# A change to a kernel

A Trainium2 kernel in Tile. Each change is traced through the code before it is run; then its result is given, and at the end why.

## The inputs

The reference program's inputs, by name, type and shape:

~~~text
x: float32 [1250, 512]
src: int32 [40000]
dst: int32 [40000]
L0_gnn_W_self: float32 [512, 512]
L0_gnn_W_neigh: float32 [512, 512]
L0_gnn_b: float32 [512]
L0_ffn_Wr_sp: float32 [512, 8]
L0_ffn_br_sp: float32 [8]
L0_ffn_Wr_fq: float32 [512, 8]
L0_ffn_br_fq: float32 [8]
L0_ffn_Ws1: float32 [512, 256]
L0_ffn_bs1: float32 [256]
L0_ffn_Ws2: float32 [256, 512]
L0_ffn_bs2: float32 [512]
L0_ffn_W1_sp: float32 [8, 512, 256]
L0_ffn_b1_sp: float32 [8, 256]
L0_ffn_W2_sp: float32 [8, 256, 512]
L0_ffn_b2_sp: float32 [8, 512]
L0_ffn_W1_fq: float32 [8, 512, 256]
L0_ffn_b1_fq: float32 [8, 256]
L0_ffn_W2_fq: float32 [8, 256, 512]
L0_ffn_b2_fq: float32 [8, 512]
L1_gnn_Wk: float32 [512, 256]
L1_gnn_bk: float32 [256]
L1_gnn_Wq: float32 [512, 256]
L1_gnn_bq: float32 [256]
L1_gnn_Wv: float32 [512, 256]
L1_gnn_bv: float32 [256]
L1_gnn_Wa: float32 [256, 512]
L1_gnn_ba: float32 [512]
L1_gnn_Wf: float32 [512, 512]
L1_gnn_bf: float32 [512]
L1_ffn_W_gate: float32 [512, 8]
L1_ffn_b_gate: float32 [8]
L1_ffn_W_thr: float32 [512, 1]
L1_ffn_b_thr: float32 [1]
L1_ffn_W_exp: float32 [8, 512, 512]
L1_ffn_b_exp: float32 [8, 512]
~~~

## The kernel

This version passes the check below. Parts that the changes do not touch are left out, as marked.

~~~python
from contextlib import ExitStack
import concourse.bass as bass
import concourse.tile as tile
from concourse import mybir
from concourse.bass import ds
from concourse.masks import make_identity
from concourse._compat import with_exitstack
FP = mybir.dt.float32
FR = mybir.dt.float32r
HP = mybir.dt.float16
I32 = mybir.dt.int32
U16 = mybir.dt.uint16
AF = mybir.ActivationFunctionType
OP = mybir.AluOpType
# ... lines 15 to 18 left out
N = 1250
D = 512
E = 8
H = 8
DK = 32
NE = 40000
TP = 125
NT = N // TP
KD = D // 128
S = 2 * NT
OV = 2 * E
NB = OV + 16 + 2 * E
# ... lines 31 to 38 stand in the diff
EC = NE // TP
CW = 14
W = 44
NC = N + W
BEHIND = 1
NSTEP = 2 * KD + NT * (2 * KD + 1)
MAGIC = 1.5 * 2.0 ** 23
@with_exitstack
def kernel_body(ctx: ExitStack, tc: tile.TileContext, a: dict, out: bass.AP):
    nc = tc.nc
    PS = bass.MemoryType.PSUM
    const = ctx.enter_context(tc.tile_pool(name="const", bufs=1))
    persist = ctx.enter_context(tc.tile_pool(name="persist", bufs=1))
    dram = ctx.enter_context(tc.tile_pool(name="dram", bufs=1, space=bass.MemoryType.DRAM))
    stage = ctx.enter_context(tc.tile_pool(name="stage", bufs=2))
    small = ctx.enter_context(tc.tile_pool(name="small", bufs=3))
    xnp = ctx.enter_context(tc.tile_pool(name="xnp", bufs=2))
    def tok(i):
        return slice(i * TP, (i + 1) * TP)
    def wide(i):
        return slice(i * TP, i * TP + 128)
    def split(hi, lo, src, engine=nc.vector):
        nc.scalar.copy(hi, src)
        engine.tensor_tensor(lo, src, hi.bitcast(FP), OP.subtract)
    def fill(s, *parts):
        at, shapes = 0, []
        for m in parts:
# ... lines 66 to 68 left out
            shapes.append((at, k, c))
            at += k * c
        return s, shapes
    def fetch(stage, *parts):
        return fill(stage.tile([128, KD * D], FP, name="ws", tag="ws"), *parts)
    def halves(fetched, pool, which=None, first=0, by_pool=False):
        s, shapes = fetched
        r = []
        for q, (at, k, c) in enumerate(shapes):
            if which in (None, q):
                hi, lo = (pool.tile([128, k, c], FR, name=f"{n}{first + q}", tag=f"{n}{first + q}") for n in ("wh", "wl"))
                split(hi, lo, s[:, at:at + k * c].rearrange("p (k c) -> p k c", k=k), nc.gpsimd if by_pool else nc.vector)
                r.append((hi, lo))
        return r
    def mm3(ps, lhs, rhs, start=True, stop=True):
        n = len(lhs)
        for q, ((lh, ll), (rh, rl)) in enumerate(zip(lhs, rhs)):
            nc.tensor.matmul(ps, lh, rh, start=start and q == 0, stop=False)
            nc.tensor.matmul(ps, lh, rl, start=False, stop=False)
            nc.tensor.matmul(ps, ll, rh, start=False, stop=stop and q == n - 1)
# ... lines 89 to 95 left out
    kept = const.tile([TP, NT, 2], FP, name="kept")
    Ysd = dram.tile([NB * 128, D], FP, name="Ysd")
# ... lines 98 to 111 left out
    slot_i = const.tile([TP, S], I32, name="slot_i")
    gate = const.tile([TP, S], FP, name="gate")
# ... lines 114 to 118 left out
    def stats(i, keep=None):
        st = small.tile([TP, 6], FP, name="st")
        nc.vector.bn_stats(st, x[:, i, :])
        mv = small.tile([TP, 2], FP, name="mv")
        nc.vector.bn_aggr(mv, st)
        both = small.tile([TP, 2], FP, name="both") if keep is None else keep[:, i, :]
        rstd, shift = both[:, 0:1], both[:, 1:2]
        nc.scalar.activation(rstd, mv[:, 1:2], AF.Sqrt, bias=eps)
        nc.vector.reciprocal(rstd, rstd)
        nc.vector.scalar_tensor_tensor(shift, mv[:, 0:1], -1.0, rstd, op0=OP.mult, op1=OP.mult)
        return rstd, shift
    def normed(i, scales, by_vector=False, pool=None):
        xn = (pool or xnp).tile([TP, D], FP, name="xn")
        if by_vector:
            nc.vector.tensor_scalar(xn, x[:, i, :], scales[0], scales[1], op0=OP.mult, op1=OP.add)
            return xn
        nc.scalar.activation(xn, x[:, i, :], AF.Identity, bias=scales[1], scale=scales[0])
        return xn
    def transposed(hi, lo, src, psum):
        pt = psum.tile([128, KD, TP], FP, name="pt", tag="sm")
        for k in range(KD):
            nc.tensor.transpose(pt[:, k, :], src[:, k * 128:(k + 1) * 128], ident[:TP, :TP])
        split(hi, lo, pt)
# ... lines 142 to 156 left out
    def spread(i, rows, xt, psum):
        xn = normed(i, stats(i))
# ... lines 159 to 171 left out
    def routed(i, xt, psum):
# ... lines 173 to 176 left out
        q = slice(2 * i, 2 * i + 2)
        w = [TP, 2, E]
        nc.vector.tensor_tensor(lgt[:, q], p[:TP, :2 * E].rearrange("p (s e) -> p s e", s=2), br, OP.add)
        nc.vector.tensor_reduce(gate[:, q], lgt[:, q], AX.X, OP.max)
        nc.vector.tensor_tensor(dif[:, q], lgt[:, q], gate[:, q, None].to_broadcast(w), OP.subtract)
        nc.vector.tensor_scalar(lgt[:, q], dif[:, q], 0.0, -float(E), op0=OP.is_equal, op1=OP.mult)
        nc.vector.tensor_tensor(lgt[:, q], lgt[:, q], e_i[:, None, :].to_broadcast(w), OP.add)
        nc.vector.tensor_reduce(gate[:, q], lgt[:, q], AX.X, OP.min)
        nc.vector.tensor_tensor(O[:, i].rearrange("p (s e) -> p s e", s=2), lgt[:, q],
                                gate[:, q, None].to_broadcast(w), OP.is_equal)
        yield
    def sm(psum, name):
        return psum.tile([128, BANK], FP, name=name, tag="sm")
    regs = const.tile([1, NG * GC + 1], I32, name="regs")
    gctx = ExitStack()
    gp = gctx.enter_context(tc.tile_pool(name="gp", bufs=1))
    rot = gctx.enter_context(tc.tile_pool(name="rot", bufs=2))
    pre_ctx = ExitStack()
    pre = pre_ctx.enter_context(tc.tile_pool(name="pre", bufs=1))
    ids_i = pre.tile([NG, 2, GE], I32, name="ids_i")
    nc.sync.dma_start(ids_i[:, 1, :], a["dst"].rearrange("(g e) -> g e", e=GE))
    nc.scalar.dma_start(ids_i[:, 0, :], a["src"].rearrange("(g e) -> g e", e=GE))
    ci = pre.tile([TP, NT * CW], I32, name="ci")
    nc.gpsimd.iota(ci, pattern=[[1, NT * CW]], base=0, channel_multiplier=0)
    cj = gp.tile([TP, NT * CW, GC], HP, name="cj")
    nc.vector.tensor_copy(cj, ci[:, :, None].to_broadcast([TP, NT * CW, GC]))
    C = gp.tile([126, NT, NC], FR, name="C")
    Js = [gp.tile([TP, NT, W, GC], HP, name=f"J{q}") for q in range(4)]
    for J in Js:
        nc.scalar.mul(J.rearrange("p a b c -> p (a b c)"), eps.to_broadcast([TP, NT * W * GC]), 0.0)
    for i in range(NT):
        (nc.scalar if i % 2 else nc.sync).dma_start(x[:, i, :], a["x"][tok(i), :])
    fetched = [fetch(stage, a[n]) for n in ("W_neighT", "W_selfT")]
# ... lines 210 to 216 stand in the diff
        fl = pre.tile([NG, GC + 2], FP, name="fl")
        nc.vector.tensor_copy(fl[:, :1], dst4[:, 0, 0:1])
        nc.vector.tensor_scalar(fl[:, 1:GC], dst4[:, 1:, 0], fl[:, 0:1], None, op0=OP.subtract)
        nc.vector.tensor_reduce(fl[:, GC:GC + 1], ids_i[:, 1, :], AX.X, OP.max)
        dl = pre.tile([NG, GE], FP, name="dl")
        dl4 = dl.rearrange("g (c e) -> g c e", e=TP)
        nc.vector.tensor_tensor(dl4, dst4, dst4[:, :, 0:1].to_broadcast([NG, GC, TP]), OP.subtract)
        ext = pre.tile([NG, 4], FP, name="ext")
        nc.vector.tensor_reduce(ext[:, 0:1], dl, AX.X, OP.max)
# ... lines 226 to 233 left out
        pf = pss.tile([1, GC + 2, NG], FP, name="pf", tag="sm")
        for q in range(GC + 2):
            nc.tensor.transpose(pf[:, q, :], fl[:, q:q + 1], ident[:NG, :NG])
        frow = pre.tile([1, GC + 2, NG], FP, name="frow")
        nc.vector.tensor_copy(frow, pf)
# ... lines 239 to 248 left out
        hi = pre.tile([NG, GE], FP, name="hi")
        nc.vector.tensor_scalar(hi, ids_i[:, 0, :], 1.0 / TP, -0.496, op0=OP.mult, op1=OP.add)
        nc.vector.tensor_scalar(hi, hi, MAGIC, MAGIC, op0=OP.add, op1=OP.subtract)
        lo = pre.tile([NG, GE], FP, name="lo")
        nc.vector.scalar_tensor_tensor(lo, hi, -float(TP), ids_i[:, 0, :], op0=OP.mult, op1=OP.add)
        nc.vector.scalar_tensor_tensor(dl, hi, float(CW), dl, op0=OP.mult, op1=OP.add)
# ... lines 255 to 261 left out
        wp = ph.enter_context(tc.tile_pool(name="wp", bufs=2))
# ... lines 263 to 265 left out
        def prepared(i):
            xn = normed(i, stats(i))
# ... lines 268 to 273 left out
        def steps():
            ws = []
            for f in fetched:
                hi, lo = (wp.tile([128, KD, D], FR, name=n, tag=n) for n in ("wh", "wl"))
                for k in range(KD):
                    part = f[0][:, k * D:(k + 1) * D]
# ... lines 280 to 315 left out
        with tc.If(bad_v == 0) as cond:
            with ExitStack() as arm:
                with tc.tile_pool(name="oh", bufs=4) as oh, \
                        tc.tile_pool(name="psc", bufs=4, space=PS) as psc:
                    work = steps()
                    why = dict(min_val=0, skip_runtime_bounds_check_because="checked before the branch")
                    def load_regs(at, n, engines, most):
                        _, v = nc.values_load_multi_w_load_instructions(
# ... lines 324 to 333 left out
                    for g in range(NG):
                        if g % 16 == 15 and g // 16 < 4:
                            clear(g // 16)
                        if g % 4 == 0:
                            base = load_regs(g // 2, 2, [PE, ACT], N - 1)
                            based = load_regs(NG // 2 + g // 2, 2, [DVE], N - 1)
# ... lines 340 to 342 left out
                        nc.vector.tensor_tensor(
                            J[:, :, :CW, :], cj.rearrange("p (i d) c -> p i d c", d=CW),
                            cells[:, 0, g, None, None, :].to_broadcast(shape), OP.is_equal)
                        L = oh.tile([TP, TP, GC], HP, name="L")
                        nc.vector.tensor_tensor(
                            L, cj[:, :TP], cells[:, 1, g, None, :].to_broadcast([TP, TP, GC]), OP.is_equal)
                        pc = psc.tile([TP, NT, W], FP, name="pc")
# ... lines 350 to 354 left out
                        todo.append((g, pc, (base, based)[g % 2][g % 4 // 2]))
                        if len(todo) > BEHIND:
                            merge(*todo.pop(0))
                        for _ in range((g + 1) * NSTEP // NG - g * NSTEP // NG):
                            next(work, None)
                    for t in todo:
                        merge(*t)
                    for _ in work:
                        pass
                fill(fetched[1][0], a["L0_ffn_Ws1"], a["L0_ffn_Ws2"])
# ... lines 365 to 372 stand in the diff
                            ni = min(4, NT - i0)
                            pt = psct.tile([128, 4, 126], FR, name="ptc")
                            for i in range(ni):
                                nc.tensor.transpose(pt[:, i, :], C[:, i0 + i, wide(j)], identr[:126, :126])
                            nc.scalar.activation(
                                ct[:, i0 * TP:(i0 + ni) * TP].rearrange("p (i q) -> p i q", q=TP),
                                pt[:TP, :ni, :TP].bitcast(FP), AF.Copy, accum_out=degs[:, b:b + 1])
                        nc.sync.dma_start(CTd[j], ct)
                        deg = small.tile([TP, 1], FP, name="deg")
                        nc.vector.tensor_reduce(deg, degs, AX.X, OP.add)
                        pa = sm(pss, "pa")
                        for i in range(NT):
                            for q, xw in enumerate((XWh, XWl)):
                                nc.tensor.matmul(pa, C[:TP, i, wide(j)], xw[:, i, :],
                                                 start=(i + q == 0), stop=(i + q == NT))
                            if i == NT // 2 and len(todo) > 1:
                                next(todo.pop(0), None)
                        for t in todo:
                            next(t)
                        todo.append(finish(j, pa[:TP], deg))
                        if j < NT - 1:
                            next(todo[-1])
        with cond.Else():
            with ExitStack() as arm:
                cp = arm.enter_context(tc.tile_pool(name="scp", bufs=1))
                psc = arm.enter_context(tc.tile_pool(name="spsc", bufs=1, space=PS))
                for _ in steps():
# ... lines 400 to 405 left out
                for q, n in enumerate(("src", "dst")):
                    nc.sync.dma_start(ids2[:, q, :], a[n].rearrange("(p c) -> p c", p=TP))
                nc.vector.tensor_copy(ids, ids2)
                cols_i = ints[:, 2 * EC:2 * EC + N + 6]
                nc.gpsimd.iota(cols_i, pattern=[[1, N + 6]], base=0, channel_multiplier=0)
                nc.vector.tensor_copy(cols[:, :N + 6], cols_i)
                oh = arm.enter_context(tc.tile_pool(name="soh", bufs=2))
                for q in range(4):
                    clear(q)
                for j in range(NT):
                    pc = psc.tile([TP, 3, BANK], FP, name="spc")
                    for c in range(EC):
                        od = oh.tile([TP, TP], HP, name="od")
                        nc.vector.tensor_scalar(od, cols[:, tok(j)], ids[:, 1, c:c + 1], None, op0=OP.is_equal)
                        os_ = flats[c % 2][:, :N]
                        nc.vector.tensor_scalar(os_, cols[:, :N], ids[:, 0, c:c + 1], None, op0=OP.is_equal)
                        for b in range(3):
                            w = min(BANK, N - b * BANK)
# ... lines 424 to 432 stand in the diff
                    pa = sm(pss, "spa")
                    for i in range(NT):
                        pt = sm(pss, "sptc")
                        both = xnp.tile([TP, D], FP, name="both", tag="xn")
                        cf, ci_ = both[:, :TP], both[:, 128:128 + TP]
                        nc.vector.tensor_copy(cf, ct[:, tok(i)])
                        nc.tensor.transpose(pt[:TP, :TP], cf, ident[:TP, :TP])
                        nc.vector.tensor_copy(ci_, pt[:TP, :TP])
                        for q, xw in enumerate((XWh, XWl)):
                            nc.tensor.matmul(pa[:TP], ci_, xw[:, i, :].bitcast(FP),
                                             start=(i + q == 0), stop=(i + q == NT))
                    parts = finish(j, pa[:TP], deg)
                    if j < NT - 1:
                        next(parts)
                        next(parts)
                    if j < NT - 2:
                        next(parts)
                fill(fetched[1][0], a["L0_ffn_Ws1"], a["L0_ffn_Ws2"])
    def stacked_rows(pool, rows, name):
        n = sum(r.shape[0] for r in rows)
        s = xnp.tile([n, D], FP, name="stk", tag="xn")
# ... lines 454 to 457 left out
        t = pool.tile([96, D], FR, name=name)
        nc.vector.memset(t.bitcast(FP), 0.0)
        for q in (0, 64):
            nc.scalar.copy(t[q:q + n], s)
        nc.vector.tensor_tensor(t[32:32 + n], s, t[:n].bitcast(FP), OP.subtract)
        return t
    def stacked_gates(pool, G, n, psum, name):
        t = pool.tile([96, NP], FR, name=name)
        nc.gpsimd.memset(t.bitcast(FP), 0.0)
        for i0 in range(0, NT, 4):
            ni = min(4, NT - i0)
            pt = psum.tile([128, BANK], FP, name="ptg", tag="sm")
            for i in range(ni):
                nc.tensor.transpose(pt[:n, tok(i)], G[:, i0 + i, :], ident[:TP, :TP])
            src, c = pt[:n, :ni * TP], slice(i0 * TP, (i0 + ni) * TP)
            for q in range(2):
                nc.scalar.copy(t[32 * q:32 * q + n, c], src)
# ... lines 475 to 483 stand in the diff
        b1 = bp.tile([128, 2 * E + 1, 2], FP, name="b1")
        nc.sync.dma_start(b1, a["b1_rows"].rearrange("e p m -> p e m"))
        list_i = bp.tile([128, NB], I32, name="list_i")
        regs2 = bp.tile([1, 9], I32, name="regs2")
        hsh, hsl = (bp.tile([128, 2, NU * 256], FR, name=n) for n in ("hsh", "hsl"))
        def rows_of(cols):
            xg = ep.tile([128, 2, D], FR, name="xg", tag="xg", bufs=4)
            for q in range(2):
                nc.gpsimd.indirect_dma_start(xg[:, q, :].bitcast(FP), None, xnd[:, :],
                                             bass.IndirectOffsetOnAxis(ap=cols[:, q:q + 1], axis=0))
            return xg
        def turned(xg):
            xs = [ep.tile([128, KD, 256], FR, name=f"xs{q}", tag=f"xs{q}") for q in range(2)]
            for b in range(2):
                pt = pss.tile([128, KD, 128], FR, name="ptx", tag="sm")
                for k in range(KD):
                    nc.tensor.transpose(pt[:, k, :], xg[:, b, k * 128:(k + 1) * 128], identr)
                split(*(t[:, :, b * 128:(b + 1) * 128] for t in xs), pt.bitcast(FP))
            return xs
        def first_product(xs, w1, bias, h=None, lo=nc.vector):
            hh, hl = h or (ep.tile([128, 2, 256], FR, name=n, tag=n) for n in ("hh", "hl"))
            for m in range(2):
                p = sm(pss, "ph")
                f = slice(m * 128, (m + 1) * 128)
                mm3(p[:, :256], [(w1[0][:, k, f], w1[1][:, k, f]) for k in range(KD)],
                    [(xs[0][:, k, :], xs[1][:, k, :]) for k in range(KD)])
                g = ep.tile([128, 256], FP, name="g", tag="g")
                nc.scalar.activation(g, p[:, :256], AF.Gelu, bias=bias[:, m:m + 1])
                nc.vector.tensor_copy(hh[:, m, :], g)
                lo.tensor_tensor(hl[:, m, :], g, hh[:, m, :].bitcast(FP), OP.subtract)
            return hh, hl
        def second_product(h, w2, dst):
            y = ep.tile([128, 2, D], FP, name="y", tag="y")
# ... lines 517 to 529 left out
        def shared_in(u):
            us = slice(u * 256, (u + 1) * 256)
            xs = turned(units.pop(0))
            return lambda: first_product(xs, ws1, b1[:, 0, :], (hsh[:, :, us], hsl[:, :, us]), nc.gpsimd if u < 2 else nc.vector)
        def shared_out(i):
            p = sm(pss, "psh")
            nc.tensor.matmul(p, Gs[:, wide(i)], b2s, start=True, stop=False)
            mm3(p, [(hsh[:, m, wide(i)], hsl[:, m, wide(i)]) for m in range(2)],
                [(ws2[0][:, m, :], ws2[1][:, m, :]) for m in range(2)], start=False)
            nc.vector.tensor_tensor(x[:, i, :], x[:, i, :], p[:TP], OP.add)
# ... lines 540 to 542 left out
        fr = ph.enter_context(ExitStack())
        fp = fr.enter_context(tc.tile_pool(name="fp", bufs=1))
# ... lines 545 to 578 left out
        with tc.high_priority():
            O8 = O[:, :NT].rearrange("p i (s e) -> p (i s) e", s=2)
            pr = pss.tile([TP, NT + 1, 2 * E], FP, name="prk", tag="sm")
# ... lines 582 to 608 left out
            first = fp.tile([TP, 2, S], FP, name="first")
# ... lines 610 to 630 left out
        with tc.high_priority(2000):
# ... lines 632 to 638 left out
            num = fp.tile([1, 9], FP, name="num")
# ... lines 640 to 658 left out
        def of_any(ex, st):
            bias = ep.tile([128, 2], FP, name="bias", tag="bias")
# ... lines 661 to 673 left out
        def bring(z):
            return weights(z) + (rows_of(list_i[:, block(z):block(z) + 2]),)
        def gather(i):
            yg = ep.tile([TP, D], FP, name="yg", tag="yg", bufs=3)
# ... lines 678 to 681 left out
        got = [bring(z) for z in range(3)]
        def first(z):
            xs = turned(got[z][2])
            w1, = halves(got[z][0], ep, 0, by_pool=z == 0)
            return lambda: first_product(xs, w1, got[z][1])
        nxt = first(0)
        n_ov = nc.values_load(regs2[0:1, 0:1], max_val=8, **why)
        with tc.For_i(1, n_ov, 1) as k:
            ex = nc.values_load(regs2[0:1, ds(k + 1, 1)], engines=SPe, max_val=2 * E - 1, **why)
            f, bias = of_any(ex, stage)
            cur = ep.tile([128, 2], I32, name="cur", tag="cur")
            nc.vector.tensor_copy(cur, list_i[:, ds(k * 2 + OV, 2)])
            v1, v2 = halves(f, ep)
            second_product(first_product(turned(rows_of(cur)), v1, bias), v2, Ysd[ds((k * 2 + OV) * 128, 256), :])
        ws2, = halves(f_sh, bp, 1, by_pool=True)
        h = nxt()
        nxt = first(1)
        n = len(order)
        done = 0
        for z in range(n):
            if z + 3 < n:
                got.append(bring(z + 3))
            w2, = halves(got[z][0], ep, 1)
            if z + 1 < n:
                h1 = nxt()
            if z + 2 < n:
                nxt = first(z + 2)
            second_product(h, w2, Ysd[block(z) * 128:(block(z) + 2) * 128, :])
            h = h1
            if z == 2:
                Gs, b2s = biases()
            if z > E + 1 and done < NT:
                for i in range(done, min(NT, done + 2)):
                    gather(i)
# ... lines 716 to 904 stand in the diff
        pss = ph.enter_context(tc.tile_pool(name="lps", bufs=8, space=PS))
        fetched = [fetch(stage, a["L1_ffn_W_exp"][e]) for e in range(2)]
        E1 = E + 1
        wg_s = lp.tile([128, KD, E1], FP, name="wg_s")
        nc.sync.dma_start(wg_s[:, :, :E], a["L1_ffn_W_gate"].rearrange("(k p) e -> p k e", p=128))
        nc.sync.dma_start(wg_s[:, :, E:], a["L1_ffn_W_thr"].rearrange("(k p) e -> p k e", p=128))
        wg = [lp.tile([128, (KD - 1) * E1 + 128], FR, name=f"wg{q}") for q in range(2)]
        for t in wg:
            nc.gpsimd.memset(t[:, KD * E1:].bitcast(FP), 0.0)
        split(wg[0][:, :KD * E1], wg[1][:, :KD * E1], wg_s.rearrange("p k e -> p (k e)"))
        bg = lp.tile([TP, E1], FP, name="bg")
        nc.sync.dma_start(bg[:, :E], a["L1_ffn_b_gate"][None, :].to_broadcast([TP, E]))
        nc.sync.dma_start(bg[:, E:], a["L1_ffn_b_thr"][None, :].to_broadcast([TP, 1]))
        bexp = stacked_rows(lp, [a["L1_ffn_b_exp"]], "bexp")
        xTh, xTl = (lp.tile([128, KD, NP], FR, name=n) for n in ("gxTh", "gxTl"))
        for t in (xTh, xTl):
            nc.gpsimd.memset(t[:, :, N:].bitcast(FP), 0.0)
# ... lines 922 to 930 stand in the diff
            transposed(xTh[:, :, tok(i)], xTl[:, :, tok(i)], xn, pss)
# ... lines 932 to 938 stand in the diff
        W1 = lp.tile([TP, NT, E1], FP, name="W1")
        nc.vector.tensor_tensor(W1, pl, bg[:, None].to_broadcast([TP, NT, E1]), OP.add)
        mx = lp.tile([TP, NT], FP, name="gmx")
        wide8 = [TP, NT, E]
        nc.vector.tensor_reduce(mx, W1[:, :, :E], AX.X, OP.max)
        nc.vector.tensor_tensor(W1[:, :, :E], W1[:, :, :E], mx[:, :, None].to_broadcast(wide8), OP.subtract)
        nc.vector.tensor_scalar(W1[:, :, E:], W1[:, :, E:], -1.0, None, op0=OP.mult)
        nc.scalar.activation(W1, W1, AF.Exp)
        den = lp.tile([TP, NT], FP, name="gden")
        nc.vector.tensor_reduce(den, W1[:, :, :E], AX.X, OP.add)
        nc.vector.reciprocal(den, den)
        thr = lp.tile([TP, NT], FP, name="thr")
        nc.vector.tensor_scalar(thr[:, :, None], W1[:, :, E:], 1.0, None, op0=OP.add)
        nc.vector.reciprocal(thr, thr)
        nc.vector.tensor_scalar(thr, thr, 0.25, None, op0=OP.mult)
        G = lp.tile([TP, NT, E], FP, name="gG")
        nc.vector.tensor_tensor(G, W1[:, :, :E], den[:, :, None].to_broadcast(wide8), OP.mult)
        nc.vector.tensor_tensor(G, G, thr[:, :, None].to_broadcast(wide8), OP.subtract)
        nc.vector.tensor_scalar(G, G, 0.0, None, op0=OP.max)
        nc.vector.tensor_reduce(den, G, AX.X, OP.add)
        nc.vector.scalar_tensor_tensor(den, den, 0.0, den, op0=OP.is_equal, op1=OP.add)
        nc.vector.reciprocal(den, den)
        nc.vector.tensor_tensor(G, G, den[:, :, None].to_broadcast(wide8), OP.mult)
        def expert(e, w, i):
            p = sm(pss, "pe")
            mm3(p, [(xTh[:, k, wide(i)], xTl[:, k, wide(i)]) for k in range(KD)],
                [(w[0][:, k, :], w[1][:, k, :]) for k in range(KD)])
            nc.vector.scalar_tensor_tensor(x[:, i, :], p[:TP], G[:, i, e:e + 1], x[:, i, :], op0=OP.mult, op1=OP.add)
        for e in range(E):
            if e + 1 < E:
                if e > 0:
                    fetched.append(fetch(stage, a["L1_ffn_W_exp"][e + 1]))
            for i in range(NT):
                expert(e, w, i)
                if i == 2 and e + 1 < E:
                    nxt = halves(fetched[e + 1], wp)[0]
# ... lines 975 to 1014 left out
~~~

## The check

Each version is built for the chip and then run in the instruction-level simulator with its race detector on. The run must end, and the outputs must be finite and agree with the reference within bounds. A version can fail by a data race, a semaphore race, a deadlock, NaN or inf, wrong values, a read of memory that it has not written, or a refusal by the build. The simulator fills memory that was never written with NaN and refuses most reads of bytes that still belong to an earlier tile. Tile gives a tile its slot at its first write; tiles of one tag take their slots in the order in which the code first writes them, while other ready work may be reordered; a deadlock over slots is found when the kernel is built.

## Change 1, to the kernel above

~~~diff
--- before.py
+++ after.py
@@ -31,8 +31,7 @@
 EPS = 1e-5
 BANK = 512
 NU = 5
-NP = 1254
-SP = 418
+NP = 1256
 GE = 500
 NG = NE // GE
 GC = GE // TP
@@ -210,7 +209,7 @@
     b_gnn0 = gp.tile([TP, D], FP, name="b_gnn0")
     nc.gpsimd.dma_start(b_gnn0, a["L0_gnn_b"][None, :].to_broadcast([TP, D]))
     nc.gpsimd.memset(C.bitcast(FP), 0.0)
-    CTd = dram.tile([NT, TP, NP], U16, name="CTd")
+    CTd = dram.tile([NT, TP, N], U16, name="CTd")
     with gctx as ph:
         pss = ph.enter_context(tc.tile_pool(name="pss", bufs=4, space=PS))
         dst4 = ids_i[:, 1, :].rearrange("g (c e) -> g c e", e=TP)
@@ -365,8 +364,7 @@
                 with tc.tile_pool(name="ctp", bufs=2) as ctp, tc.tile_pool(name="psct", bufs=4, space=PS) as psct:
                     todo = []
                     for j in range(NT):
-                        ct = ctp.tile([TP, NP], U16, name="ct")
-                        nc.vector.memset(ct[:, N:], 0)
+                        ct = ctp.tile([TP, N], U16, name="ct")
                         degs = small.tile([TP, 3], FP, name="degs")
                         nc.vector.memset(degs, 0.0)
                         for b, i0 in enumerate(range(0, NT, 4)):
@@ -424,9 +422,8 @@
                             nc.tensor.matmul(pc[:, b, :w], od, os_[:, b * BANK:b * BANK + w],
                                              start=(c == 0), stop=(c == EC - 1))
                     flat = pc.rearrange("p b c -> p (b c)")[:, :N]
-                    ct = cp.tile([TP, NP], U16, name="sct")
-                    nc.vector.memset(ct[:, N:], 0)
-                    nc.vector.tensor_copy(ct[:, :N], flat)
+                    ct = cp.tile([TP, N], U16, name="sct")
+                    nc.vector.tensor_copy(ct, flat)
                     nc.sync.dma_start(CTd[j], ct)
                     deg = small.tile([TP, 1], FP, name="sdeg")
                     nc.vector.tensor_reduce(deg, ct, AX.X, OP.add)
@@ -475,9 +472,10 @@
             nc.vector.tensor_tensor(t[64:64 + n, c], src, t[:n, c].bitcast(FP), OP.subtract)
         return t
     MID = 4
+    bctx, psctx = ExitStack(), ExitStack()
+    bp = bctx.enter_context(tc.tile_pool(name="bp", bufs=1))
+    pss = psctx.enter_context(tc.tile_pool(name="bps", bufs=8, space=PS))
     with ExitStack() as ph:
-        bp = ph.enter_context(tc.tile_pool(name="bp", bufs=1))
-        pss = ph.enter_context(tc.tile_pool(name="bps", bufs=8, space=PS))
         stage2 = ph.enter_context(tc.tile_pool(name="bstage", bufs=2))
         stages = [stage2, stage2, stage, stage]
         ep = ph.enter_context(tc.tile_pool(name="ep", bufs=2))
@@ -716,189 +714,236 @@
                 done += 2
             if z % 3 == 2 and z > 2 and z // 3 <= MID:
                 shared_out(z // 3 - 1)
-        for i in range(MID, NT):
-            shared_out(i)
-    THIRDS = [(0, 500, 4), (500, 376, 3), (875, 376, 3)]
+        held = list(range(MID, NT))
+    THIRDS = [(0, 500, 4), (500, 500, 4), (1000, 250, 2)]
+    COLS = [500, 500, 256]
     Qd = dram.tile([2, H * DK, NP], FP, name="Qd")
     Kd = dram.tile([2, H * DK, NP], FP, name="Kd")
-    with ExitStack() as ph:
-        ap = ph.enter_context(tc.tile_pool(name="ap", bufs=1))
-        KS = ap.tile([96, H, NP], FR, name="KS")
-        V = ap.tile([TP, NT, H // 2, 3, DK], FP, name="V")
-        nc.gpsimd.memset(V[:, :, :, 1, :], 1.0)
-        with ExitStack() as fr:
-            fp = fr.enter_context(tc.tile_pool(name="dfp", bufs=1))
-            f2 = fr.enter_context(tc.tile_pool(name="df2", bufs=3))
-            pss = fr.enter_context(tc.tile_pool(name="dps", bufs=8, space=PS))
-            f_qk = fetch(stage, a["L1_gnn_Wq"], a["L1_gnn_Wk"])
-            f_v = fetch(stage, a["L1_gnn_Wv"])
-            bqk = fp.tile([128, 2, 2], FP, name="bqk")
-            nc.sync.dma_start(bqk[:, 0, :], a["bq_cols"])
-            nc.sync.dma_start(bqk[:, 1, :], a["bk_cols"])
-            bv = fp.tile([TP, H * DK], FP, name="bv")
-            nc.sync.dma_start(bv, a["L1_gnn_bv"][None, :].to_broadcast([TP, H * DK]))
-            xTh, xTl = (fp.tile([128, KD, NP], FR, name=n) for n in ("dxTh", "dxTl"))
-            for t in (xTh, xTl):
-                nc.gpsimd.memset(t[:, :, N:].bitcast(FP), 0.0)
-            def queries_keys(c0):
-                c = slice(c0, c0 + SP)
-                xs = [(xTh[:, k, c], xTl[:, k, c]) for k in range(KD)]
-                for q, dst in ((1, Kd), (0, Qd)):
-                    for m in range(2):
-                        f = slice(m * 128, (m + 1) * 128)
-                        p = sm(pss, "pqk")
-                        mm3(p[:, :SP], [(wqk[q][0][:, k, f], wqk[q][1][:, k, f]) for k in range(KD)], xs)
-                        hi, lo = (f2.tile([128, SP], FR, name=n) for n in ("qh", "ql"))
-                        b = bqk[:, q, m:m + 1]
-                        nc.scalar.activation(hi, p[:, :SP], AF.Identity, bias=b)
-                        nc.vector.scalar_tensor_tensor(lo, p[:, :SP], b, hi.bitcast(FP), op0=OP.add, op1=OP.subtract)
-                        for z, t in enumerate((hi, lo)):
-                            nc.sync.dma_start(dst[z, f, c], t.bitcast(FP))
-                    if q == 1:
-                        for z, h in enumerate((0, 1, 0)):
-                            nc.sync.dma_start(KS[z * DK:(z + 1) * DK, :, c].bitcast(FP),
-                                              Kd[h, :, c].rearrange("(h p) c -> p h c", p=DK))
-            def values(i):
-                p = sm(pss, "pv")
-                mm3(p[:, :H * DK], [(xTh[:, k, wide(i)], xTl[:, k, wide(i)]) for k in range(KD)],
-                    [(wv[0][:, k, :], wv[1][:, k, :]) for k in range(KD)])
-                pairs = dict(q=2, d=DK)
-                nc.vector.tensor_tensor(V[:, i, :, 0::2, :], p[:TP, :H * DK].rearrange("p (h q d) -> p h q d", **pairs),
-                                        bv.rearrange("p (h q d) -> p h q d", **pairs), OP.add)
-            done = 0
-            for i in range(NT):
-                yg = f2.tile([TP, D], FP, name="yg")
-                c = 2 * i + 1
-                nc.gpsimd.indirect_dma_start(yg, None, Ysd[:, :],
-                                             bass.IndirectOffsetOnAxis(ap=slot_i[:, c:c + 1], axis=0))
-                nc.vector.scalar_tensor_tensor(x[:, i, :], yg, gate[:, c:c + 1], x[:, i, :], op0=OP.mult, op1=OP.add)
-                xn = normed(i, stats(i), pool=f2)
-                transposed(xTh[:, :, tok(i)], xTl[:, :, tok(i)], xn, pss)
-                nc.gpsimd.tensor_tensor(x[:, i, :], x[:, i, :], xn, OP.add)
-                if i == 0:
-                    wqk = halves(f_qk, fp)
-                    wv, = halves(f_v, fp, first=2)
-                if i in (3, 6, 9):
-                    queries_keys((i // 3 - 1) * SP)
-                    for t in range(done, i if i < NT - 1 else NT):
-                        values(t)
-                    done = i
-        ep = ph.enter_context(tc.tile_pool(name="dep", bufs=2))
-        e1 = ph.enter_context(tc.tile_pool(name="de1", bufs=1))
-        psc = ph.enter_context(tc.tile_pool(name="dpsc", bufs=3, space=PS))
-        pso = ph.enter_context(tc.tile_pool(name="dpso", bufs=2, space=PS))
-        ba = e1.tile([128, KD], FP, name="ba")
-        nc.sync.dma_start(ba, a["ba_cols"])
-        bf = e1.tile([TP, D], FP, name="bf")
-        nc.sync.dma_start(bf, a["L1_gnn_bf"][None, :].to_broadcast([TP, D]))
-        def queries(t, pr):
+    dend = dram.tile([2, 2, 2, 2000], FP, name="dend")
+    vctx, actx = ExitStack(), ExitStack()
+    vp = vctx.enter_context(tc.tile_pool(name="vp", bufs=1, side="right"))
+    V = vp.tile([TP, NT, H // 2, 3, DK], FP, name="V")
+    nc.gpsimd.memset(V[:, :, :, 1, :], 1.0)
+    with ExitStack() as fr:
+        f2 = fr.enter_context(tc.tile_pool(name="df2", bufs=3, side="right"))
+        fp = fr.enter_context(tc.tile_pool(name="dfp", bufs=1, side="right"))
+        f_v = fetch(stage, a["L1_gnn_Wv"])
+        f_qk = fetch(stage, a["L1_gnn_Wq"], a["L1_gnn_Wk"])
+        bqk = fp.tile([128, 2, 2], FP, name="bqk")
+        nc.sync.dma_start(bqk[:, 0, :], a["bq_cols"])
+        nc.sync.dma_start(bqk[:, 1, :], a["bk_cols"])
+        bv = fp.tile([TP, H * DK], FP, name="bv")
+        nc.sync.dma_start(bv, a["L1_gnn_bv"][None, :].to_broadcast([TP, H * DK]))
+        xTh, xTl = (fp.tile([128, KD, NP], FR, name=n) for n in ("dxTh", "dxTl"))
+        for t in (xTh, xTl):
+            nc.gpsimd.memset(t[:, :, N:].bitcast(FP), 0.0)
+        def bring(i):
+            yg = f2.tile([TP, D], FP, name="yg")
+            c = 2 * i + 1
+            nc.gpsimd.indirect_dma_start(yg, None, Ysd[:, :],
+                                         bass.IndirectOffsetOnAxis(ap=slot_i[:, c:c + 1], axis=0))
+            nc.vector.scalar_tensor_tensor(x[:, i, :], yg, gate[:, c:c + 1], x[:, i, :], op0=OP.mult, op1=OP.add)
+            xn = normed(i, stats(i), pool=f2)
+            nc.gpsimd.tensor_tensor(x[:, i, :], x[:, i, :], xn, OP.add)
+            return xn
+        def queries_keys(t):
             c0, n, _ = THIRDS[t]
-            q = ep.tile([96, 2, BANK], FR, name="QS", tag="QS")
-            for z, h in enumerate((0, 0, 1)):
-                nc.sync.dma_start(q[z * DK:(z + 1) * DK, :, :n].bitcast(FP),
-                                  Qd[h, pr * 64:(pr + 1) * 64, c0:c0 + n].rearrange("(h p) c -> p h c", p=DK))
-            return q
-        def counts(t, j):
-            c0, n, _ = THIRDS[t]
-            ct = ep.tile([TP, BANK], U16, name="ct", tag="ct", bufs=14)
-            nc.sync.dma_start(ct[:, :n], CTd[j, :, c0:c0 + n])
-            return ct
-        steps = [(t, pr, j) for t in range(3) for pr in range(H // 2) for j in range(NT)]
-        QSs, CTs, num, den, oT, o1 = {}, {}, {}, {}, {}, {}
-        QSs[0, 0] = queries(0, 0)
-        for j in range(NT):
-            CTs[0, j] = counts(0, j)
-        f = fetch(stage, a["L1_gnn_Wa"])
-        wa, = halves(f, e1)
-        f = fetch(stage, a["L1_gnn_Wf"])
-        wf, = halves(f, e1, first=1)
-        def score(s):
-            t, pr, j = steps[s]
-            c0, n, _ = THIRDS[t]
-            if j == 2:
-                nxt = (t, pr + 1) if pr < 3 else (t + 1, 0)
-                if nxt[0] < 3:
-                    QSs[nxt] = queries(*nxt)
-            if pr == 3 and t < 2 and j >= 2:
-                CTs[t + 1, j - 2] = counts(t + 1, j - 2)
-            if pr == 0 and t > 0 and j < 2:
-                CTs[t, 8 + j] = counts(t, 8 + j)
-            p = psc.tile([128, 2, BANK], FP, name="sc")
-            for q in range(2):
-                nc.tensor.matmul(p[:, q, :n], KS[:, 2 * pr + q, wide(j)], QSs[t, pr][:, q, :n], start=True, stop=True)
-            ex = ep.tile([TP, 2, BANK], FP, name="ex", tag="ex", bufs=4)
-            nc.scalar.activation(ex[:, :, :n], p[:TP, :, :n], AF.Exp, scale=float(DK) ** -0.5)
-            nc.vector.scalar_tensor_tensor(ex[:, :, :n], ex[:, :, :n], 3.0e38,
-                                           CTs[t, j][:, None, :n].to_broadcast([TP, 2, n]), op0=OP.min, op1=OP.mult)
-            return ex
-        def weighed(t, pr, po):
-            n = THIRDS[t][1]
-            m = pr // 2
-            if pr % 2 == 0:
-                num[m] = e1.tile([128, BANK], FP, name=f"num{m}", tag="num")
-                den[m] = e1.tile([128, BANK], FP, name=f"den{m}", tag="den")
-            for q in range(2):
-                r = slice((pr % 2 * 2 + q) * DK, (pr % 2 * 2 + q + 1) * DK)
-                v, w = (po[(3 * q + z) * DK:(3 * q + z + 1) * DK, :n] for z in (0, 1 - 2 * q))
-                nc.scalar.activation(num[m][r, :n], v, AF.Relu)
+            w = COLS[t]
+            c = slice(c0, c0 + n)
+            xs = [(xTh[:, k, c0:c0 + w], xTl[:, k, c0:c0 + w]) for k in range(KD)]
+            for q, dst in ((1, Kd), (0, Qd)):
+                for m in range(2):
+                    f = slice(m * 128, (m + 1) * 128)
+                    p = sm(pss, "pqk")
+                    mm3(p[:, :w], [(wqk[q][0][:, k, f], wqk[q][1][:, k, f]) for k in range(KD)], xs)
+                    hi, lo = (f2.tile([128, 500], FR, name=nm, bufs=2)[:, :n] for nm in ("qh", "ql"))
+                    b = bqk[:, q, m:m + 1]
+                    nc.scalar.activation(hi, p[:, :n], AF.Identity, bias=b)
+                    nc.vector.scalar_tensor_tensor(lo, p[:, :n], b, hi.bitcast(FP), op0=OP.add, op1=OP.subtract)
+                    for z, s in enumerate((hi, lo)):
+                        nc.sync.dma_start(dst[z, f, c], s.bitcast(FP))
+                if q == 1:
+                    for z, h in enumerate((0, 1, 0)):
+                        nc.sync.dma_start(KS[z * DK:(z + 1) * DK, :, c].bitcast(FP),
+                                          Kd[h, :, c].rearrange("(h p) c -> p h c", p=DK))
+        def values(i):
+            p = sm(pss, "pv")
+            mm3(p[:, :H * DK], [(xTh[:, k, wide(i)], xTl[:, k, wide(i)]) for k in range(KD)],
+                [(wv[0][:, k, :], wv[1][:, k, :]) for k in range(KD)])
+            pairs = dict(q=2, d=DK)
+            nc.vector.tensor_tensor(V[:, i, :, 0::2, :], p[:TP, :H * DK].rearrange("p (h q d) -> p h q d", **pairs),
+                                    bv.rearrange("p (h q d) -> p h q d", **pairs), OP.add)
+        for i in held[:3]:
+            shared_out(i)
+        del held[:3]
+        ready = [bring(i) for i in range(2)]
+        wv, = halves(f_v, fp, first=2)
+        wqk = halves(f_qk, fp, by_pool=True)
+        waiting = []
+        for i in range(NT):
+            if held:
+                shared_out(held.pop(0))
+                if not held:
+                    bctx.close()
+            if i + 2 < NT:
+                ready.append(bring(i + 2))
+            transposed(xTh[:, :, tok(i)], xTl[:, :, tok(i)], ready[i], pss)
+            waiting.append(i)
+            if i in (3, 7, 9):
+                if i == 3:
+                    ap = actx.enter_context(tc.tile_pool(name="ap", bufs=2))
+                    KS = ap.tile([96, H, NP], FR, name="KS", bufs=1)
+                    nc.gpsimd.memset(KS[:, :, N:].bitcast(FP), 0.0)
+                queries_keys(THIRDS.index(next(t for t in THIRDS if t[0] + t[1] == (i + 1) * TP)))
+            while len(waiting) > (0 if i == NT - 1 else 1):
+                values(waiting.pop(0))
+    psctx.close()
+    octx, lctx = ExitStack(), ExitStack()
+    e1 = octx.enter_context(tc.tile_pool(name="de1", bufs=1, side="right"))
+    e2 = octx.enter_context(tc.tile_pool(name="de2", bufs=2, side="right"))
+    psc = lctx.enter_context(tc.tile_pool(name="dpsc", bufs=3, space=PS))
+    pso = lctx.enter_context(tc.tile_pool(name="dpso", bufs=2, space=PS))
+    def queries(t, pr):
+        c0, n, _ = THIRDS[t]
+        q = ap.tile([96, 2, BANK], FR, name="QS", tag="QS")
+        if COLS[t] > n:
+            nc.gpsimd.memset(q[:, :, n:COLS[t]].bitcast(FP), 0.0)
+        for z, h in enumerate((0, 0, 1)):
+            nc.sync.dma_start(q[z * DK:(z + 1) * DK, :, :n].bitcast(FP),
+                              Qd[h, pr * 64:(pr + 1) * 64, c0:c0 + n].rearrange("(h p) c -> p h c", p=DK))
+        return q
+    def counts(t, j):
+        c0, n, _ = THIRDS[t]
+        ct = ap.tile([TP, 500], U16, name="ct", tag="ct", bufs=14)
+        nc.sync.dma_start(ct[:, :n], CTd[j, :, c0:c0 + n])
+        return ct
+    steps = [(t, pr, j) for t in range(3) for pr in range(H // 2) for j in range(NT)]
+    QSs, CTs, num, den, oT, o1 = {}, {}, {}, {}, {}, {}
+    QSs[0, 0] = queries(0, 0)
+    for j in range(NT):
+        CTs[0, j] = counts(0, j)
+    f_a = fetch(stage, a["L1_gnn_Wa"])
+    f_f = fetch(stage, a["L1_gnn_Wf"])
+    ba = e1.tile([128, KD], FP, name="ba")
+    nc.sync.dma_start(ba, a["ba_cols"])
+    bf = e1.tile([TP, D], FP, name="bf")
+    nc.sync.dma_start(bf, a["L1_gnn_bf"][None, :].to_broadcast([TP, D]))
+    def score(s):
+        t, pr, j = steps[s]
+        c0, n, _ = THIRDS[t]
+        if j == 2:
+            nxt = (t, pr + 1) if pr < 3 else (t + 1, 0)
+            if nxt[0] < 3:
+                QSs[nxt] = queries(*nxt)
+        if pr == 3 and t < 2 and j >= 2:
+            CTs[t + 1, j - 2] = counts(t + 1, j - 2)
+        if pr == 0 and t > 0 and j < 2:
+            CTs[t, 8 + j] = counts(t, 8 + j)
+        p = psc.tile([128, 2, BANK], FP, name="sc")
+        w = COLS[t]
+        for q in range(2):
+            nc.tensor.matmul(p[:, q, :w], KS[:, 2 * pr + q, wide(j)], QSs[t, pr][:, q, :w], start=True, stop=True)
+        ex = ex_pool.tile([TP, 2, BANK], FP, name="ex", tag="ex")
+        nc.scalar.activation(ex[:, :, :n], p[:TP, :, :n], AF.Exp, scale=float(DK) ** -0.5)
+        nc.vector.scalar_tensor_tensor(ex[:, :, :n], ex[:, :, :n], 3.0e38,
+                                       CTs[t, j][:, None, :n].to_broadcast([TP, 2, n]), op0=OP.min, op1=OP.mult)
+        return ex
+    def weighed(t, pr, po):
+        n = THIRDS[t][1]
+        m = pr // 2
+        if pr % 2 == 0:
+            num[m] = e1.tile([128, 500], FP, name=f"num{m}", tag="num", bufs=2)
+            den[m] = e1.tile([128, 500], FP, name=f"den{m}", tag="den", bufs=2)
+        for q in range(2):
+            r = slice((pr % 2 * 2 + q) * DK, (pr % 2 * 2 + q + 1) * DK)
+            v, w = (po[(3 * q + z) * DK:(3 * q + z + 1) * DK, :n] for z in (0, 1 - 2 * q))
+            nc.scalar.activation(num[m][r, :n], v, AF.Relu)
+            if t < 2:
+                nc.scalar.copy(den[m][r, :n], w)
+                nc.sync.dma_start(dend[0, t, m, None, (2 * (pr % 2) + q) * 500:(2 * (pr % 2) + q + 1) * 500], den[m][r, :n][:1])
+            else:
                 nc.vector.tensor_scalar(den[m][r, :n], w, 1.2e-38, None, op0=OP.max)
-        def shares(t, m):
-            n = THIRDS[t][1]
-            if m == 0:
-                oT[t] = [e1.tile([128, 2, BANK], FR, name=f"oT{q}", tag=f"oT{q}") for q in range(2)]
+    def shares(t, m):
+        n = THIRDS[t][1]
+        if m == 0:
+            oT[t] = [e1.tile([128, 2, 500], FR, name=f"oT{q}", tag=f"oT{q}") for q in range(2)]
+        if t < 2:
+            sq = e2.tile([TP, 16], FP, name="sq", tag="sq")
+            nc.sync.dma_start(sq, dend[0, t, m].rearrange("(a b) -> a b", b=16))
+            nc.vector.tensor_scalar(sq, sq, 1.2e-38, None, op0=OP.max)
+            nc.vector.reciprocal(sq, sq)
+            nc.sync.dma_start(dend[1, t, m].rearrange("(a b) -> a b", b=16), sq)
+            for h in range(4):
+                nc.sync.dma_start(den[m][h * DK:(h + 1) * DK], dend[1, t, m, None, h * 500:(h + 1) * 500].to_broadcast([DK, 500]))
+            nc.gpsimd.tensor_tensor(num[m], num[m], den[m], OP.mult)
+        else:
             nc.vector.reciprocal(den[m][:, :n], den[m][:, :n])
             nc.vector.tensor_tensor(num[m][:, :n], num[m][:, :n], den[m][:, :n], OP.mult)
-            nc.scalar.copy(oT[t][0][:, m, :n], num[m][:, :n])
-            nc.gpsimd.tensor_tensor(oT[t][1][:, m, :n], num[m][:, :n], oT[t][0][:, m, :n].bitcast(FP), OP.subtract)
-        def out_a(t, f):
-            c0, n, _ = THIRDS[t]
-            if f == 0:
-                o1[t] = [e1.tile([128, KD, 504], FR, name=f"o1{q}", tag=f"o1{q}") for q in range(2)]
-            p = pso.tile([128, BANK], FP, name="pa", tag="po")
-            fs = slice(f * 128, (f + 1) * 128)
-            mm3(p[:, :n], [(wa[0][:, m, fs], wa[1][:, m, fs]) for m in range(2)],
-                [(oT[t][0][:, m, :n], oT[t][1][:, m, :n]) for m in range(2)])
-            g = ep.tile([128, BANK], FP, name="g1", tag="g1")
-            nc.scalar.activation(g[:, :n], p[:, :n], AF.Relu, bias=ba[:, f:f + 1])
-            hi, lo = (o[:, f, :n] for o in o1[t])
-            nc.vector.tensor_copy(hi, g[:, :n])
-            nc.gpsimd.tensor_tensor(lo, g[:, :n], hi.bitcast(FP), OP.subtract)
-        def out_f(t, u):
-            i = THIRDS[t][0] // TP + u
-            p = pso.tile([128, BANK], FP, name="pf", tag="po")
-            mm3(p[:TP], [tuple(o[:, k, u * TP:(u + 1) * TP] for o in o1[t]) for k in range(KD)],
-                [(wf[0][:, k, :], wf[1][:, k, :]) for k in range(KD)])
-            r = ep.tile([TP, D], FP, name="r", tag="r")
-            nc.vector.tensor_tensor(r, p[:TP], bf, OP.add)
-            nc.vector.scalar_tensor_tensor(x[:, i, :], r, 0.0, x[:, i, :], op0=OP.max, op1=OP.add)
-            stats(i, kept)
-        AHEAD = 2
-        exs = {s: score(s) for s in range(AHEAD)}
-        later = []
-        for s, (t, pr, j) in enumerate(steps):
-            if s + AHEAD < len(steps):
-                exs[s + AHEAD] = score(s + AHEAD)
-            n = THIRDS[t][1]
-            if j == 0:
-                po = pso.tile([128, BANK], FP, name="po", tag="po")
-            for q in range(2):
-                nc.tensor.matmul(po[q * 64:(q + 1) * 64, :n], V[:, j, pr, q:q + 2, :], exs[s][:, q, :n],
-                                 start=(j == 0), stop=(j == NT - 1))
-            del exs[s]
-            if j == NT - 1:
-                weighed(t, pr, po)
-                if pr % 2:
-                    shares(t, pr // 2)
-                if pr == 3:
-                    later = [[(out_a, f) for f in range(KD)], [(out_f, u) for u in range(2)],
-                             [(out_f, u) for u in range(2, THIRDS[t][2])]]
-                    tt = t
-                elif later:
-                    for fn, u in later.pop(0):
-                        fn(tt, u)
-        for part in later:
-            for fn, u in part:
-                fn(tt, u)
+        nc.scalar.copy(oT[t][0][:, m, :n], num[m][:, :n])
+        (nc.gpsimd if t < 2 else nc.vector).tensor_tensor(
+            oT[t][1][:, m, :n], num[m][:, :n], oT[t][0][:, m, :n].bitcast(FP), OP.subtract)
+    def out_a(t, f, bank):
+        n, w = THIRDS[t][1], COLS[t]
+        if f == 0:
+            o1[t] = [e1.tile([128, KD, 504], FR, name=f"o1{q}", tag=f"o1{q}") for q in range(2)]
+            for o in o1[t]:
+                nc.gpsimd.memset(o[:, :, n:n + 4].bitcast(FP), 0.0)
+        p = bank("pa")
+        fs = slice(f * 128, (f + 1) * 128)
+        mm3(p[:, :n], [(wa[0][:, m, fs], wa[1][:, m, fs]) for m in range(2)],
+            [(oT[t][0][:, m, :n], oT[t][1][:, m, :n]) for m in range(2)])
+        g = e2.tile([128, 500], FP, name="g1", tag="g1")
+        nc.scalar.activation(g[:, :n], p[:, :n], AF.Relu, bias=ba[:, f:f + 1])
+        hi, lo = (o[:, f, :n] for o in o1[t])
+        nc.vector.tensor_copy(hi, g[:, :n])
+        nc.gpsimd.tensor_tensor(lo, g[:, :n], hi.bitcast(FP), OP.subtract)
+    def out_f(t, u, bank):
+        i = THIRDS[t][0] // TP + u
+        p = bank("pf")
+        mm3(p, [tuple(o[:, k, u * TP:u * TP + 128] for o in o1[t]) for k in range(KD)],
+            [(wf[0][:, k, :], wf[1][:, k, :]) for k in range(KD)])
+        r = e2.tile([TP, D], FP, name="r", tag="r")
+        nc.vector.tensor_tensor(r, p[:TP], bf, OP.add)
+        nc.vector.scalar_tensor_tensor(x[:, i, :], r, 0.0, x[:, i, :], op0=OP.max, op1=OP.add)
+        stats(i, kept)
+    def bank(name):
+        return pso.tile([128, BANK], FP, name=name, tag="po")
+    AHEAD = 2
+    ex_pool = lctx.enter_context(tc.tile_pool(name="dex", bufs=4))
+    exs = {s: score(s) for s in range(AHEAD)}
+    later = []
+    for s, (t, pr, j) in enumerate(steps):
+        if s == 4:
+            wa, = halves(f_a, e1, by_pool=True)
+        if s == 8:
+            wf, = halves(f_f, e1, first=1, by_pool=True)
+        if s + AHEAD < len(steps):
+            exs[s + AHEAD] = score(s + AHEAD)
+        n = THIRDS[t][1]
+        if j == 0:
+            po = bank("po")
+        for q in range(2):
+            nc.tensor.matmul(po[q * 64:(q + 1) * 64, :n], V[:, j, pr, q:q + 2, :], exs[s][:, q, :n],
+                             start=(j == 0), stop=(j == NT - 1))
+        del exs[s]
+        if j == NT - 1:
+            weighed(t, pr, po)
+            if pr % 2:
+                shares(t, pr // 2)
+            if pr == 3:
+                later = [[], [(out_a, f) for f in range(KD)] , [(out_f, u) for u in range(2)],
+                         [(out_f, u) for u in range(2, THIRDS[t][2])]]
+                tt = t
+            elif later:
+                for fn, u in later.pop(0):
+                    fn(tt, u, bank)
+    for part in later:
+        for fn, u in part:
+            fn(tt, u, bank)
+    lctx.close()
+    actx.close()
+    octx.close()
+    vctx.close()
     with ExitStack() as ph:
         lp = ph.enter_context(tc.tile_pool(name="lp", bufs=1))
         wp = ph.enter_context(tc.tile_pool(name="lwp", bufs=2))
@@ -922,9 +967,9 @@
         lgT = lp.tile([E1, NP], FP, name="glgT")
         def gates(c0):
             p = sm(pss, "pg")
-            mm3(p[:, :SP], [tuple(t[:, k * E1:k * E1 + 128] for t in wg) for k in range(KD)],
-                [(xTh[:, k, c0:c0 + SP], xTl[:, k, c0:c0 + SP]) for k in range(KD)])
-            nc.scalar.copy(lgT[:, c0:c0 + SP], p[:E1, :SP])
+            mm3(p[:, :418], [tuple(t[:, k * E1:k * E1 + 128] for t in wg) for k in range(KD)],
+                [(xTh[:, k, c0:c0 + 418], xTl[:, k, c0:c0 + 418]) for k in range(KD)])
+            nc.scalar.copy(lgT[:, c0:c0 + 418], p[:E1, :418])
         fx = ph.enter_context(tc.tile_pool(name="fx", bufs=3))
         for i in range(NT):
             xn = normed(i, (kept[:, i, 0:1], kept[:, i, 1:2]), i % 2, fx)
@@ -932,7 +977,7 @@
             if i == 1:
                 w = halves(fetched[0], wp)[0]
             if i in (3, 6, 9):
-                gates((i // 3 - 1) * SP)
+                gates((i // 3 - 1) * 418)
         pl = pss.tile([TP, NT, E1], FP, name="gpl", tag="sm")
         for i in range(NT):
             nc.tensor.transpose(pl[:, i, :], lgT[:, tok(i)], ident[:E1, :E1])
~~~

### Trace

1. Hunks in order.
 - Constants: NP 1254 becomes 1256, and SP is removed.
 - CTd, `ct` and `sct` shrink to N = 1250 columns, and their tail memsets go.
 - `bp` and the PSUM pool `bps` move to `bctx` and `psctx`. The last `shared_out` calls become `held`.
 - The attention phase is rewritten: THIRDS, COLS, Qd/Kd, a DRAM tile `dend`, right-side pools `vp`, `df2`, `dfp`, `de1` and `de2`, left pools `ap` and `dex`, PSUM `dpsc` and `dpso`, and a `later` list of four parts.
 - `gates` uses 418 in place of SP.

2. Does any reader of CTd still want columns past 1249? `counts` reads `CTd[j, :, c0:c0 + n]` with (0,500), (500,500) and (1000,250), so it ends at 1250. The writers fill `ct` in blocks of 4, 4 and 2 tokens × 125 = 1250 columns, and the other arm copies `flat`, also 1250 wide. The degree sum over `sct` loses only zeros. This closes.

3. `held` is [4..9]. Tiles 4, 5 and 6 go first, then 7, 8 and 9 at i = 0, 1 and 2. `bctx.close()` comes at i = 2, and `ap` opens at i = 3. Is `x[:, i]` complete before `bring(i)`? `bring(4)` comes at i = 2, after the first three calls; `bring(7)` comes at i = 5, after tile 7 at i = 0; `bring(9)` comes at i = 7. Yes. `shared_out` looks up `pss` when called, and that name still holds `bps`. The pool behind `Gs` is chosen in left-out lines (`biases()`), so nothing is concluded about it.

4. Can the `xn` ring deadlock? `df2` has 3 buffers. Trip i holds ready[i], ready[i+1] and ready[i+2], which is three. `bring(i + 2)` takes the slot of xn(i-1), whose last reader, `transposed(i-1)`, was issued a trip earlier. At i = 8 and 9 nothing new is brought. No cycle.

5. Column ranges of xTh/xTl: `queries_keys` runs at i = 3, 7 and 9, where (i+1)·125 = 500, 1000 and 1250 match t = 0, 1 and 2. The widths are 500, 500 and 256, and the last reads 1000:1256. Columns 1250:1256 come from `nc.gpsimd.memset(t[:, :, N:]...)`. `values` lags one tile, so `wide(i-1)` reaches three columns into tile i, which is already transposed. The final `wide(9)` is 1125:1253, covered by the pad. KS has the same pad by its own memset, and QS columns 250:256 are zeroed for t = 2. Every operand here has a writer.

6. PSUM: `sc` is [128, 2, 512] fp32, two banks, × 3 = 6; `po` takes 2 more, giving 8 after `psctx.close()`. Each matmul output starts on a bank boundary and is at most 512 wide, within the one-bank rule of the Trainium skill's "PSUM — Partial Sum Buffer". GpSimd's new operands are all SBUF, so its lack of PSUM access is not hit.

7. `dend` path, t = 0, m = 0: pr 0 writes 0:500 and 500:1000, and pr 1 writes 1000:1500 and 1500:2000. `shares` runs at odd pr, reads 2000 values as [125, 16], inverts them, writes `dend[1]`, and broadcasts four 500-wide rows into `den[m]`. All 2000 elements are written before the read, and these are Tile-tracked tiles, so Tile orders the DMAs. With n = 250 the t = 2 branch stays in SBUF and slices `:n` throughout. Closed.

8. o1: for t = 0, `out_f` with u = 3 reads 375:503, and the memset covers 500:504. For t = 2, u = 1 reads 125:253, and the memset covers 250:254. Covered.

9. SBUF: the listed attention pools come to about 161120 B against about 157650 B before, a growth of some 3.5 KB. The whole total needs left-out const and persist tiles, so it cannot be formed. Closing order is LIFO on each side: dex then ap on the left; e2, e1, vp on the right.

10. Is every entry of `later` executed? At pr == 3 of a third, `later` becomes four parts: `[]`, `out_a` × 4, `out_f` 0–1, and `out_f` from 2 on. At each `j == NT - 1` the code takes `if pr == 3:` or else `elif later:` with one `later.pop(0)`. Trips after t = 0:
 - (1, pr 0) pops `[]`.
 - (1, pr 1) pops the four `out_a`.
 - (1, pr 2) pops `out_f` 0 and 1.
 - (1, pr 3) enters the first branch and assigns a new list to `later`, with `[(out_f, 2), (out_f, 3)]` of t = 0 still inside the old one.

 The old code had three parts, exactly consumed by pr 0, 1 and 2. The new leading `[]` shifts the rest by one, so the last part is lost.

11. The second hand-over is the same: after t = 1 the list is replaced at (2, pr 3), losing `out_f` 2 and 3 of t = 1. Only t = 2's list is drained by `for part in later:`, and there the fourth part is `range(2, 2)`, empty. Token tiles i = 0 + 2, 3 and 4 + 2, 3, that is 2, 3, 6 and 7, never pass through `out_f`.

12. What depends on those calls? `out_f` adds the relu result to `x[:, i, :]` and runs `stats(i, kept)`, which is the only printed writer of `kept[:, i, :]`. The final phase runs `normed(i, (kept[:, i, 0:1], kept[:, i, 1:2]), i % 2, fx)` for all ten i. At i = 2 the ScalarE Identity activation takes scale and bias from `kept[:, 2, :]`, which no printed line has written. `kept` is a `const` tile with bufs=1, so its unwritten bytes are the simulator's NaN fill. Could a left-out line fill `kept`? The printed callers in the earlier layer use `stats(i)` without it; if an unseen line did fill it, the missing additions to x would still give wrong values.

13. `gates` with literal 418: starts 0, 418 and 836 end at 1254 ≤ 1256, and `lgT` is read only to 1250. Harmless.

14. Weighing: the lost parts are decided by Python at trace time, so they occur on every schedule. No build refusal or deadlock was found ahead of them. The first bad event forecast is the read of never-written `kept[:, 2, :]`, with wrong x rows ranked behind. The forecast is a failure through an unwritten read.

Verdict before the run: it reads memory that it has not written, or goes out of bounds (chance of passing: 4 in 100).

### Result

The version read memory that it had not written, or went out of bounds.

~~~text
RuntimeError: Attempt to read data for sbuf tensor kept_82 (id: 10) accessed memory that's uninitialized
~~~

## Trying a fix

Steps 10 to 12 found this fault: `kept_82` is the tile `kept`, unwritten for token tiles 2, 3, 6 and 7. A fourth hand-over slot is needed; popping at `pr == 3` before `later` is replaced supplies it and keeps the new leading delay. No other printed queue drops work.

~~~diff
--- before.py
+++ after.py
@@ -931,11 +931,11 @@
             if pr % 2:
                 shares(t, pr // 2)
+            if later:
+                for fn, u in later.pop(0):
+                    fn(tt, u, bank)
             if pr == 3:
                 later = [[], [(out_a, f) for f in range(KD)] , [(out_f, u) for u in range(2)],
                          [(out_f, u) for u in range(2, THIRDS[t][2])]]
                 tt = t
-            elif later:
-                for fn, u in later.pop(0):
-                    fn(tt, u, bank)
     for part in later:
         for fn, u in part:
~~~

Each list has four parts and now four pops before its replacement, so `out_f` 2 and 3 run for t = 0 and 1 with `tt` still naming the old third. All ten `kept` rows get a writer. No tile grows; `o1` is read to its end before the next `out_a`. The added `po` tiles are filled and read at once, so a slot deadlock is unlikely. A wrong value hidden behind the first error remains the main risk. Chance of passing: 85 in 100.

The patched version passed the check.

The run met no unwritten read, race or deadlock; the patched version was not run on a chip. The patch cures the fault and keeps the leading `[]`, giving up nothing. By the code, though not run, joining the two `out_f` parts would also mend it, so "A fourth hand-over slot is needed" is too strong. "Each list has four parts and now four pops before its replacement" is false for t = 2, whose list the closing loop drains. "No other printed queue drops work" rests on the left-out `finish`.

## Why change 1 failed

The rule comes from the check: a version can fail by a read of memory that it has not written. Before the change, each third's list had three parts, and for t = 0 and 1 the next third's `pr` 0, 1 and 2 popped all three before `pr == 3` rebound `later`; the closing loop drained the list of t = 2. Not run: by the code, a chip would use stale bytes for the missing scales, and `x` would lack four tiles' additions, so results would be wrong.

The trace in hindsight. The forecast was right. Steps 10 and 11 decided it by counting parts against pops, and step 12 tied the lost calls to unwritten scales. Recounted and found to hold: the `dend` total 125 × 16 = 2000; PSUM 6 + 2 = 8 banks; the listed pools 161120 B, a growth of about 3.5 KB. The result settles step 12's doubt that an unseen line might fill all of `kept`. Step 9's space total no longer matters, since the build went through. Step 3 left `Gs` to unprinted lines, and the passing run shows no fault there. The wrong rows of `x` that step 14 ranked second share the same cause, and the patched version passes with its values within bounds.

To carry over. When a list of deferred work gains an entry, count the pops before the list is rebound, and check that no entry remains, for each round including the last; then see which tiles only the dropped calls write.
